# A change to a kernel

A Trainium2 kernel in raw Bass. Each change is traced through the code before it is run; then its result is given, and at the end why.

## The inputs

From the reference program:

~~~python
kernel_name = 'mk_xattn_seq_d2_seqx_r8_9a1179'
~~~

The reference program's inputs, by name, type and shape:

~~~text
x: float32 [4, 256, 256]
ctx_1024: float32 [4, 1601, 128]
mask_BxS2_bk0: bool [4, 1601]
L0_xattn_ln_q_g: float32 [256]
L0_xattn_ln_q_b: float32 [256]
L0_xattn_Wq: float32 [256, 1024]
L0_xattn_Wkv: float32 [128, 2048]
L0_xattn_Wo: float32 [1024, 256]
L0_xattn_attn_gate: float32 [1]
L0_xattn_ln_ff_g: float32 [256]
L0_xattn_ln_ff_b: float32 [256]
L0_xattn_W1: float32 [256, 1024]
L0_xattn_W2: float32 [1024, 256]
L0_xattn_ff_gate: float32 [1]
L1_xattn_W_mem: float32 [256, 128]
L1_xattn_W_gate: float32 [256, 512]
L1_xattn_b_gate: float32 [256]
L1_xattn_norm_w: float32 [256]
~~~

## The kernel

This version passes the check below. Parts that the changes do not touch are left out, as marked.

~~~python
import concourse.bass as bass
from concourse import mybir
from contextlib import ExitStack
F32 = mybir.dt.float32
F32R = mybir.dt.float32r
U8 = mybir.dt.uint8
ACT = mybir.ActivationFunctionType
ALU = mybir.AluOpType
AX = mybir.AxisListType
P = 128
BIG = 2.0 ** 100
RECIPROCAL_PARTS = 4
PAIRS = 8
KEY_GROUPS = 7
SCORE_STEPS = 8
AHEAD = {"S": PAIRS, "M": PAIRS, "N": PAIRS, "R": PAIRS, "K": PAIRS, "L": PAIRS, "U": PAIRS, "A": PAIRS, "D": PAIRS, "E": PAIRS,
# ... lines 17 to 20 left out
def items(words):
    return [(w[0],) + tuple(int(n) for n in w.split(".")[1:]) for w in words.split()]
# ... lines 23 to 44 left out
def cross_attention_kernel(nc, x, media, media_mask, ln_q_g, ln_q_b, Wq, Wkv, Wo, attn_gate,
                           ln_ff_g, ln_ff_b, W1, W2, ff_gate, W_mem, W_gate, b_gate, norm_w, out):
    BATCH, TOK, DIM = x.shape
    KEYS, MED = media.shape[1:]
    INNER = Wq.shape[1]
    FF = W1.shape[1]
    HD = 64
    QT = TOK // P
    DT = DIM // P
    FT = FF // P
    KT = -(-KEYS // P)
    TAIL = KEYS - (KT - 1) * P
    GROUPS = -(-KT // 2)
    KPAD = KEYS + KEYS % 2
    assert QT == 2 and DT == 2 and MED == P and TOK == 256 and KT % 2 == 1
    CHUNKS = [(0, 402), (402, 802), (802, 1202), (1202, KPAD)]
    NCH = len(CHUNKS)
    HALVES = [(0, 802), (802, KEYS)]
    LN_EPS, RMS_EPS = 1e-5, 1e-6
# ... lines 64 to 68 left out
    ABANKS = 4
    BODY = body_order()
    FIRST = first_order(BODY)
    LAST = [i for i in BODY if i[1] < AHEAD[i[0]]]
# ... lines 73 to 76 left out
        for item in BODY:
# ... lines 78 to 83 left out
    BANK = side_banks()
# ... lines 85 to 90 left out
        for item in order:
# ... lines 92 to 102 left out
    out_v = out.rearrange("b (t p) d -> b p t d", p=P)
    media_full = media[:, 0:(KT - 1) * P, :].rearrange("b (t p) e -> b p t e", p=P)
    media_tail = media[:, (KT - 1) * P:KEYS, :]
    LANES = 2
    assert BATCH % LANES == 0
    with ExitStack() as ctx:
        phase = ExitStack()
        def sb(name, shape, dt=F32):
            return ctx.enter_context(nc.sbuf_tensor(name, shape, dt))
        def ph(name, shape, dt=F32):
            return phase.enter_context(nc.sbuf_tensor(name, shape, dt))
        def sem(name):
            return ctx.enter_context(nc.semaphore(name))
        ident = sb("ident", [P, P])
        ones = sb("ones", [P, P])
        mhalf = sb("mhalf", [P, QT])
# ... lines 119 to 139 stand in the diff
        normrows = ph("normrows", [4 * DT, P])
# ... lines 141 to 147 stand in the diff
        acc = ph("acc", [P, 2, 2, TOK])
        mx = ph("mx", [P, QT, 2, NCH])
        m4 = ph("m4", [P, QT, 2])
        negl = ph("negl", [P, QT, 2, HD], F32R)
# ... lines 152 to 157 stand in the diff
        wm = ph("wm", [P, DT, MED])
        bgate = ph("bgate", [1, DIM])
        wg = ph("wg", [P, 2 * DT, DIM])
        wmt = ph("wmt", [MED, DIM])
        w2 = ph("w2", [P, FT, DIM])
        normw = ph("normw", [P, DIM])
        nat1 = ph("nat1", [P, KT, MED])
# ... lines 165 to 175 stand in the diff
        uts = lanes("t_u", [MED, TOK])
        cxs = lanes("t_cx", [P, QT, DIM])
        cts = lanes("t_ct", [P, DT, TOK])
        gate_s = lanes("t_gate", [P, QT, DIM])
        fuseds = lanes("t_fused", [P, QT, DIM])
        squares = lanes("t_square", [P, QT, DIM])
        ress = lanes("t_res", [P, QT, DIM])
        l1top = lanes("t_top", [P, 2])
        l1max = lanes("t_max", [P, QT])
        l1den = lanes("t_den", [P, QT])
        l1rec = lanes("t_rec", [P, QT])
        l1sum = lanes("t_sum", [P, QT])
        ctx.enter_context(phase)
        psum = ctx.enter_context(nc.psum_tensor("psum", [P, 4096], F32))
# ... lines 190 to 197 stand in the diff
               "t_full": TUNITS, "w_full": 1, "g_full": PAIRS // 2, "k_full": NCH * PAIRS, "v_full": GROUPS * PAIRS // 2,
               "m_full": 2 * SCORE_STEPS * PAIRS, "r_full": PAIRS, "s_full": 2 * GROUPS * PAIRS, "ad_full": PAIRS,
# ... lines 200 to 203 left out
               "q_lo": PAIRS // 2, "mt_in": TUNITS, "rec_ready": RECIPROCAL_PARTS * PAIRS, "ot_ready": PAIRS,
               "x1_ready": 1, "mt_mixed": 2, "mt_lo": 2, "inv_ready": 1, "qs_ready": 1, "var_ready": 1, "z_ready": 1,
# ... lines 206 to 223 stand in the diff
        def emptied(eng, b, item):
            kind, n = item[0], item[1]
# ... lines 226 to 243 left out
        def split_mm(dst, parts):
            for n, (a, m) in enumerate(parts):
                mm = nc.tensor.matmul(dst, a, m, start=(n == 0), stop=(n == len(parts) - 1))
            return mm
        def rows_of(t):
            return P if t < KT - 1 else TAIL
        def turned(u):
            return u * TURN * P, min((u + 1) * TURN * P, KEYS)
# ... lines 252 to 259 stand in the diff
            sp.dma_start(nat0[0:TAIL, KT - 1, :], media_tail[0, :, :]).then_inc(S["media_in"], 16)
            for i, row in enumerate((ln_q_g, ln_q_b, ln_ff_g, ln_ff_b)):
                sp.dma_start(normrows[i * DT:(i + 1) * DT, :], row.rearrange("(t p) -> t p", p=P))\
                    .then_inc(S["norms_in"], 16)
            sp.dma_start(raw_kv, Wkv).then_inc(S["kv_in"], 16)
            sp.dma_start(wq[:, :, :], Wq.rearrange("(t p) n -> p t n", p=P)).then_inc(S["wq_in"], 16)
# ... lines 266 to 286 left out
            ):
                sp.dma_start(dst, src).then_inc(S["gate_weights_in"], 16)
            for dst, src in (
                (w1[:, :, :], W1.rearrange("(t p) n -> p t n", p=P)),
                (w2[:, :, :], W2.rearrange("(t p) n -> p t n", p=P)),
# ... lines 292 to 298 stand in the diff
                        .then_inc(S["media_in", lane], 16)
# ... lines 300 to 309 stand in the diff
            pool.wait_ge(S["identity"], 1)
            nc.gpsimd.affine_select(out=ident[:, :], in_=ident[:, :], compare_op=ALU.not_equal, fill=1.0,
# ... lines 312 to 314 left out
            def reciprocal_root(lane, done):
                nc.gpsimd.tensor_tensor(rstd[:, lane, :], var[:, lane, :], mhalf[:, :], ALU.pow).then_inc(S[done], 1)
            def sums(b, next_batch):
                for j in range(PAIRS):
# ... lines 319 to 327 left out
                            .then_inc(S["acc_done"], 1)
# ... lines 329 to 349 stand in the diff
                    nc.scalar.copy(norms[:, :, :], score_set[0][:, 0:4 * DT].rearrange("p (a t) -> p a t", a=4))\
                        .then_inc(S["norms_ready"], 1)
                    act.wait_ge(S["norms_ready"], 1)
                for item in order:
                    kind, n = item[0], item[1]
                    if order is FIRST and item == ("T", 1, 0):
# ... lines 356 to 361 stand in the diff
                        c0, c1 = HALVES[item[2]]
                        upto(act, "mt_mixed", b, 2 * n + item[2] + 1)
                        nc.scalar.copy(mt_hi[:, c0:c1], mt[:, c0:c1]).then_inc(S["mt_hi"], 1)
# ... lines 365 to 409 left out
            nc.scalar.activation(gates[:, :], gates[:, :], ACT.Tanh).then_inc(S["gates_ready"], 1)
# ... lines 411 to 442 stand in the diff
                    nc.scalar.activation(gms_hi[lane][:, :], lane_bank[lane][3][:, 0:TOK], ACT.Copy, scale=L1_SCALE)\
                        .then_inc(S["gm_hi_ready", lane], 1)
                for t in range(QT):
                    for lane in range(LANES):
                        need(act, ("l1_max", lane), it, QT, t + 1)
                        nc.scalar.activation(p1s[lane][:, t, 0:KEYS], lane_psum[lane][:, 0:KEYS], ACT.Exp,
                                             bias=l1max[lane][:, t:t + 1],
                                             accum_out=l1den[lane][:, t:t + 1]).then_inc(S["l1_exp", lane], 1)
                for lane in range(LANES):
                    for u in range(0, GROUPS, 2):
# ... lines 453 to 455 left out
                        nc.scalar.copy(pts[lane][0:r, 2 * u:2 * u + w, :],
                                       lane_bank[lane][u % 4][0:r, 0:w * TOK].rearrange("p (t q) -> p t q", t=w))\
                            .then_inc(S["pt_act", lane], 1)
                for lane in range(LANES):
                    need(act, ("u_psum", lane), it, 1, 1)
                    nc.scalar.copy(uts[lane][:, :], lane_bank[lane][3][:, 0:TOK]).then_inc(S["u_ready", lane], 1)
                for lane in range(LANES):
# ... lines 463 to 481 stand in the diff
            nc.vector.memset(negl[:, :, :, HD // 2:HD].bitcast(F32), 1.0 / 32)
            nc.vector.memset(mt_hi[:, KEYS:KPAD].bitcast(F32), 0.0)
            nc.vector.memset(mt_lo[:, KEYS:KPAD].bitcast(F32), 0.0).then_inc(S["consts"], 1)
# ... lines 485 to 490 stand in the diff
                    steps[0] += 1
                    instruction.then_inc(S["attention_step"], 1)
                    upto(dve, "attention_step", b, PER["attention_step"] + steps[0])
                for item in order:
                    kind, n = item[0], item[1]
                    if order is FIRST and item == ("C", 1):
                        for i, (lo, hi) in enumerate(((wk_lo, wk_hi), (wv_lo, wv_hi))):
# ... lines 498 to 503 stand in the diff
                        for t in range(QT):
# ... lines 505 to 602 left out
                    elif kind == "H":
# ... lines 604 to 608 left out
                        last.then_inc(S["x1_ready"], 1)
                assert steps[0] in (0, PER["attention_step"]), steps[0]
            attention(-1, FIRST)
            dve.wait_ge(S["x_in"], 32 * (BATCH - 1))
            dve.wait_ge(S["gates_ready"], 1)
            for b in range(BATCH - 1):
# ... lines 615 to 670 stand in the diff
                    for u in range(1, GROUPS, 2):
                        need(dve, ("pt_psum", lane), it, GROUPS, u + 1)
                        nc.vector.tensor_copy(pts[lane][:, 2 * u:2 * u + 2, :],
                                              lane_bank[lane][u % 4].rearrange("p (t q) -> p t q", t=2))\
# ... lines 675 to 706 stand in the diff
            HEAD_ROWS = (slice(0, HD), slice(HD, P))
            pe.wait_ge(S["identity"], 3)
            def transpose_tokens(dst, src):
                for t in range(DT):
                    for q in range(QT):
# ... lines 712 to 717 stand in the diff
                    nc.tensor.transpose(score_set[0][:, 0:4 * DT], normrows[:, :], ident[0:4 * DT, 0:4 * DT])\
                        .then_inc(S["norms_psum"], 1)
                held = IN_FIRST if order is FIRST else IN_BODY if order is BODY else IN_LAST
                for item in order:
# ... lines 722 to 810 left out
                    elif kind == "A":
                        if n % 2 == 0:
                            upto(pe, "v_in", b, (n // 2 + 1) * GROUPS)
                        for t in range(KT):
# ... lines 815 to 818 left out
                            for h in range(2):
                                d0 = (n % 2) * P + h * HD
                                mm(bank[h * HD:(h + 1) * HD, 0:TOK], v[0:r, (n // 2) % 2, t, d0:d0 + HD],
# ... lines 822 to 835 stand in the diff
                            last = mm(bank[h * HD:(h + 1) * HD, TOK:2 * TOK], ones[:, 0:HD],
# ... lines 837 to 842 stand in the diff
                                last = mm(bank[:, t * DIM:(t + 1) * DIM], ot[:, i, t * P:(t + 1) * P], wo[:, i, :],
# ... lines 844 to 846 left out
            pe.wait_ge(S["weights_in"], 16 * 3)
# ... lines 848 to 897 stand in the diff
                        if t == 0:
                            pe.wait_ge(S["pad_ready", lane], 1)
                        q = slice(t * P, (t + 1) * P)
                        hi, lo = mts_hi[lane], mts_lo[lane]
                        for c0 in range(0, KPAD, 512):
                            c1 = min(c0 + 512, KPAD)
# ... lines 904 to 930 left out
                for lane in range(LANES):
# ... lines 932 to 935 left out
                    last.then_inc(S["ctx_psum", lane], 1)
                for lane in range(LANES):
                    need(pe, ("ctx_ready", lane), it, 1, 1)
                    transpose_tokens(lane_bank[lane][2], cxs[lane]).then_inc(S["ct_psum", lane], 1)
                for lane in range(LANES):
                    need(pe, ("ct_ready", lane), it, 1, 1)
# ... lines 942 to 952 stand in the diff
def kernel(**inputs):
# ... lines 954 to 968 left out
~~~

## The check

Each version is built for the chip and then run in the instruction-level simulator with its race detector on. The run must end, and the outputs must be finite and agree with the reference within bounds. A version can fail by a data race, a semaphore race, a deadlock, NaN or inf, wrong values, a read of memory that it has not written, or a refusal by the build. The simulator fills memory that was never written with NaN and refuses most reads of bytes that still belong to an earlier tile. The race detector takes semaphore waits and drains, with what follows from them, as order. Queue order serves between TensorE's matmuls and transposes, except in the row-tile case below; on another engine it does not order a compute instruction's write after an earlier compute instruction's read, whatever the distance. It also counts as data races, when nothing orders them, two engines on one PSUM bank and 32-partition quadrant, reads included; two matmuls from different row tiles of one tiling mode into one bank and quadrant; and two Pool instructions in which different Q7 cores both read or both write the same 16 partitions, the cores being counted from each operand's start partition. A wait on an engine's compute instruction covers its earlier compute instructions. Most reads of SBUF or PSUM bytes last written under another tensor's name are refused, padding included.

## Change 1, to the kernel above

~~~diff
--- before.py
+++ after.py
@@ -119,21 +119,20 @@
         norms = sb("norms", [P, 4, DT])
         gates = sb("gates", [P, 2])
         xs = sb("xs", [P, BATCH, QT, DIM])
-        stat = sb("stat", [P, LANES, QT, 6])
-        mv = sb("mv", [P, LANES, QT, 2])
-        var = sb("var", [P, LANES, QT])
-        rstd = sb("rstd", [P, LANES, QT])
+        stat = sb("stat", [P, BATCH, QT, 6])
+        mv = sb("mv", [P, BATCH, QT, 2])
+        var = sb("var", [P, BATCH, QT])
+        rstd = sb("rstd", [P, BATCH, QT])
         nat0 = sb("nat0", [P, KT, MED])
         wk_hi, wk_lo = ph("wk_hi", [P, INNER], F32R), ph("wk_lo", [P, INNER], F32R)
         wv_hi, wv_lo = ph("wv_hi", [P, INNER], F32R), ph("wv_lo", [P, INNER], F32R)
         mt_hi, mt_lo = ph("mt_hi", [MED, KPAD], F32R), ph("mt_lo", [MED, KPAD], F32R)
         mt = ph("mt", [MED, KEYS])
         wq = ph("wq", [P, DT, INNER])
-        wo = ph("wo", [P, PAIRS, DIM])
+        mask8 = ph("mask8", [P, BATCH, KEYS], U8)
         k_hi, k_lo = ph("k_hi", [P, 2, KPAD], F32R), ph("k_lo", [P, 2, KPAD], F32R)
         q_hi, q_lo = ph("q_hi", [P, PAIRS, TOK], F32R), ph("q_lo", [P, PAIRS, TOK], F32R)
         maskrow = ph("maskrow", [P, KPAD], F32R)
-        mask8 = ph("mask8", [P, BATCH, KEYS], U8)
         inv8 = ph("inv8", [P, KEYS], U8)
         msum = ph("msum", [P, 6])
         qs = ph("qs", [P, 1])
@@ -141,7 +140,6 @@
         identr = ph("identr", [P, P], F32R)
         z = ph("z", [P, QT, DIM])
         zt = ph("zt", [P, DT, TOK])
-        ot = ph("ot", [P, PAIRS, TOK])
         v = ph("v", [P, 2, KT, 2 * P])
         ring = ph("ring", [P, GROUPS, 2, 2, TOK])
         raw_kv = ring[:, 0:2, :, :, :].rearrange("p g h i q -> p (g h i q)")
@@ -152,6 +150,8 @@
         nm = ph("nm", [P, TOK], F32R)
         od = ph("od", [P, 2 * TOK])
         rec = ph("rec", [P, TOK])
+        wo = ph("wo", [P, PAIRS, DIM])
+        ot = ph("ot", [P, PAIRS, TOK])
         phase.close()
         w1 = ph("w1", [P, DT, FF])
         raw_wg = ph("raw_wg", [P, DT, 2 * DIM])
@@ -165,11 +165,10 @@
         nats = [nat0, nat1]
         def lanes(name, shape, dt=F32):
             return [ph(f"{name}{lane}", shape, dt) for lane in range(LANES)]
+        zs = [ph(f"t_z{i}", [P, QT, DIM]) for i in range(BATCH)]
+        zts = [ph(f"t_zt{i}", [P, DT, TOK]) for i in range(BATCH)]
+        gts = lanes("t_gelu", [P, FT, TOK])
         mts_hi, mts_lo = lanes("t_mt_hi", [MED, KPAD], F32R), lanes("t_mt_lo", [MED, KPAD], F32R)
-        zs = lanes("t_z", [P, QT, DIM])
-        zts = lanes("t_zt", [P, DT, TOK])
-        gts = lanes("t_gelu", [P, FT, TOK])
-        x2s = lanes("t_x2", [P, QT, DIM])
         gms_hi, gms_lo = lanes("t_gm_hi", [MED, TOK], F32R), lanes("t_gm_lo", [MED, TOK], F32R)
         p1s = lanes("t_p1", [P, QT, KPAD])
         pts = lanes("t_pt", [P, KT, TOK])
@@ -190,8 +189,12 @@
         score_set = [psum[:, 1024 * i:1024 * (i + 1)] for i in range(2)]
         aux = [psum[:, 512 * i:512 * (i + 1)] for i in range(4, 8)]
         aux_pair = [psum[:, 1024 * i:1024 * (i + 1)].rearrange("p (h n) -> p h n", h=2) for i in (2, 3)]
-        wide = psum[:, 0:1024]
-        wide_next = psum[:, 1024:1536]
+        gate_psum, wmt_psum = psum[:, 1024:2048], psum[:, 512:768]
+        turn_psum = [psum[:, 0:512], psum[:, 512:1024]]
+        hidden_psum = [psum[:, 0:1024], psum[:, 1024:2048]]
+        spare = [i for i in range(ABANKS) if i not in (BANK["O", 0], BANK["A", PAIRS - 1])]
+        turn_psum += [aux[spare[0]], aux[spare[0]]]
+        ff2_psum = aux[spare[1]]
         lane_psum = [psum[:, 2048 * lane:2048 * (lane + 1)] for lane in range(LANES)]
         lane_bank = [[lane_psum[lane][:, 512 * i:512 * (i + 1)] for i in range(4)] for lane in range(LANES)]
         PER = {"media_in": 32,
@@ -206,18 +209,17 @@
                "maskrow_ready": 1, "attention_step": 7,
                "acc_done": (GROUPS - 2) * PAIRS, "acc_folded": PAIRS, "acc_ready": PAIRS, "rstd_ready": 1}
         NAMES = list(PER) + """norms_in norms_psum norms_ready kv_in wq_in weights_in consts identity kv_hi kv_split
-            gates_ready gate_weights_in wmt_psum wmt_ready late_weights_in x0_in x_in mask0_in tail_step""".split()
-        LANE_NAMES = """media_in media_t_psum media_hi media_lo pad_ready var_ready rstd_ready z_ready zt_psum zt_ready
-            ff1_psum gelu_ready ff2_psum x2_ready x2t_psum x2t_ready gm_psum gm_hi_ready gm_lo_ready l1_scores
-            l1_max l1_exp pt_psum pt_act pt_dve u_psum u_ready ctx_psum ctx_ready ct_psum ct_ready gate_psum
+            gates_ready gate_weights_in wmt_psum wmt_ready late_weights_in ff_var ff_rstd ff_z ff_turned ff_zt ff_hidden ff_gelu ff_out x2_ready x0_in x_in mask0_in tail_step""".split()
+        LANE_NAMES = """media_in media_t_psum media_hi media_lo pad_ready x2t_psum x2t_ready gm_psum gm_hi_ready gm_lo_ready
+            l1_scores l1_max l1_exp pt_psum pt_act pt_dve u_psum u_ready ctx_psum ctx_ready ct_psum ct_ready gate_psum
             gate_ready fused_ready square_ready ssq_ready rms_ready out_ready out_stored""".split()
         S = {n: sem("s_" + n) for n in NAMES}
         S.update({(n, lane): sem(f"s_{n}_{lane}") for n in LANE_NAMES for lane in range(LANES)})
-        TAIL_STEPS = 7 * LANES
-        START = {(n, lane): by for n, by in (("u_psum", 1), ("gate_ready", 1), ("out_stored", 16))
-                 for lane in range(LANES)}
-        def need(eng, name, b, per, k):
-            eng.wait_ge(S[name], b * per + (k + START.get(name, 0)))
+        TAIL_STEPS = 3 * LANES
+        ROUNDS = BATCH // LANES
+        def need(eng, name, it, per, k):
+            if it * per + k > 0:
+                eng.wait_ge(S[name], it * per + k)
         def upto(eng, name, b, k):
             if b * PER[name] + k > 0:
                 eng.wait_ge(S[name], b * PER[name] + k)
@@ -252,8 +254,6 @@
         block = ctx.enter_context(nc.Block())
         @block.sync
         def _(sp):
-            for name, value in START.items():
-                sp.sem_inc(S[name], value)
             sp.dma_start(xs[:, 0, :, :], x_v[0, :, :, :]).then_inc(S["x0_in"], 16)
             sp.dma_start(mask8[:, 0, :], media_mask[0:1, :].broadcast_to([P, KEYS])).then_inc(S["mask0_in"], 16)
             sp.dma_start(nat0[:, 0:KT - 1, :], media_full[0, :, :, :]).then_inc(S["media_in"], 16)
@@ -292,7 +292,7 @@
                 (normw[:, :], norm_w.rearrange("(a n) -> a n", a=1).broadcast_to([P, DIM])),
             ):
                 sp.dma_start(dst, src).then_inc(S["late_weights_in"], 16)
-            with sp.Fori(0, BATCH // LANES) as it:
+            for it in range(ROUNDS):
                 for lane in range(LANES):
                     need(sp, ("u_psum", lane), it, 1, 0)
                     sp.dma_start(nats[lane][:, 0:KT - 1, :], media_full[it * LANES + lane, :, :, :])\
@@ -300,10 +300,12 @@
                     sp.dma_start(nats[lane][0:TAIL, KT - 1, :], media_tail[it * LANES + lane, :, :])\
                         .then_inc(S["media_in", lane], 16)
                 for lane in range(LANES):
-                    need(sp, ("out_ready", lane), it, QT, QT)
-                    sp.dma_start(out_v[it * LANES + lane, :, :, :], ress[lane][:, :, :]).then_inc(S["out_stored", lane], 16)
+                    for t in range(QT):
+                        need(sp, ("out_ready", lane), it, QT, t + 1)
+                        sp.dma_start(out_v[it * LANES + lane, :, t, :], ress[lane][:, t, :])\
+                            .then_inc(S["out_stored", lane], 16)
             for lane in range(LANES):
-                sp.wait_ge(S["out_stored", lane], 16 * (BATCH // LANES) + START["out_stored", lane])
+                sp.wait_ge(S["out_stored", lane], 16 * QT * ROUNDS)
         @block.gpsimd
         def _(pool):
             nc.gpsimd.memset(ident[:, :], 0.0).then_inc(S["identity"], 1)
@@ -329,21 +331,46 @@
                     if next_batch and j == 3:
                         upto(pool, "var_ready", b, 2)
                         reciprocal_root(0, "rstd_ready")
+                    if not next_batch and j == 5:
+                        for i in range(BATCH - 1):
+                            pool.wait_ge(S["ff_var"], i + 1)
+                            reciprocal_root(i, "ff_rstd")
             upto(pool, "var_ready", 0, 1)
             reciprocal_root(0, "rstd_ready")
             sums(0, True)
             for b in range(1, BATCH - 1):
                 sums(b, True)
             sums(BATCH - 1, False)
-            with pool.Fori(0, BATCH // LANES) as it:
-                for lane in range(LANES):
-                    need(pool, ("var_ready", lane), it, 1, 1)
-                    reciprocal_root(lane, ("rstd_ready", lane))
+            pool.wait_ge(S["ff_var"], BATCH)
+            reciprocal_root(BATCH - 1, "ff_rstd")
+            for it in range(ROUNDS):
                 for lane in range(LANES):
                     need(pool, ("ssq_ready", lane), it, 1, 1)
                     reciprocal_root(lane, ("rms_ready", lane))
         @block.scalar
         def _(act):
+            def turned_in(i):
+                act.wait_ge(S["ff_turned"], i + 1)
+                for t in range(DT):
+                    last = nc.scalar.activation(zts[i][:, t, :], turn_psum[i][:, t * TOK:(t + 1) * TOK],
+                                                ACT.Identity, scale=norms[:, 2, t:t + 1], bias=norms[:, 3, t:t + 1])
+                last.then_inc(S["ff_zt"], 1)
+            def gelu(i, half):
+                act.wait_ge(S["ff_hidden"], 2 * i + half + 1)
+                if half == 0 and i >= LANES:
+                    act.wait_ge(S["ff_out"], i - LANES + 1)
+                nc.scalar.activation(gts[i % LANES][:, 4 * half:4 * half + 4, :],
+                                     hidden_psum[half].rearrange("p (c q) -> p c q", c=4), ACT.Gelu)\
+                    .then_inc(S["ff_gelu"], 1)
+            def finish(it, lane):
+                for t in range(QT):
+                    need(act, ("fused_ready", lane), it, QT, t + 1)
+                    nc.scalar.activation(squares[lane][:, t, :], fuseds[lane][:, t, :], ACT.Square,
+                                         accum_out=l1sum[lane][:, t:t + 1]).then_inc(S["square_ready", lane], 1)
+            def media_hi(it, lane):
+                for half, (c0, c1) in enumerate(((0, 1024), (1024, KEYS))):
+                    need(act, ("media_t_psum", lane), it, 2, half + 1)
+                    nc.scalar.copy(mts_hi[lane][:, c0:c1], lane_psum[lane][:, c0:c1]).then_inc(S["media_hi", lane], 1)
             def attention(b, order):
                 if order is FIRST:
                     act.wait_ge(S["norms_psum"], 1)
@@ -356,6 +383,12 @@
                         act.wait_ge(S["kv_in"], 16)
                         nc.scalar.copy(wk_hi[:, :], raw_kv[:, 0:INNER]).then_inc(S["kv_hi"], 1)
                         nc.scalar.copy(wv_hi[:, :], raw_kv[:, INNER:2 * INNER]).then_inc(S["kv_hi"], 1)
+                    if order is LAST and item == ("D", PAIRS - 1):
+                        turned_in(0)
+                        turned_in(1)
+                        act.wait_ge(S["wmt_psum"], 1)
+                        nc.scalar.copy(wg[:, :, :], gate_psum.rearrange("p (f n) -> p f n", f=2 * DT))\
+                            .then_inc(S["wmt_ready"], 1)
                     if kind in USES_BANK:
                         bank = aux[BANK[item]]
                     if kind == "P":
@@ -411,32 +444,33 @@
             for b in range(BATCH - 1):
                 attention(b, BODY)
             attention(BATCH - 1, LAST)
-            act.wait_ge(S["wmt_psum"], 1)
-            nc.scalar.copy(wg[:, :, :], wide.rearrange("p (f n) -> p f n", f=2 * DT))
-            nc.scalar.copy(wmt[:, :], wide_next[:, 0:DIM]).then_inc(S["wmt_ready"], 1)
-            act.wait_ge(S["x1_ready"], BATCH)
-            with act.Fori(0, BATCH // LANES) as it:
-                for lane in range(LANES):
-                    for half, (c0, c1) in enumerate(((0, 1024), (1024, KEYS))):
-                        need(act, ("media_t_psum", lane), it, 2, half + 1)
-                        nc.scalar.copy(mts_hi[lane][:, c0:c1], lane_psum[lane][:, c0:c1])\
-                            .then_inc(S["media_hi", lane], 1)
-                for lane in range(LANES):
-                    need(act, ("zt_psum", lane), it, 1, 1)
-                    for t in range(DT):
-                        last = nc.scalar.activation(zts[lane][:, t, :], lane_bank[lane][0][:, t * TOK:(t + 1) * TOK],
-                                                    ACT.Identity, scale=norms[:, 2, t:t + 1], bias=norms[:, 3, t:t + 1])
-                    last.then_inc(S["zt_ready", lane], 1)
-                for lane in range(LANES):
-                    for half in range(2):
-                        need(act, ("ff1_psum", lane), it, 2, half + 1)
-                        nc.scalar.activation(gts[lane][:, 4 * half:4 * half + 4, :],
-                                             lane_psum[lane][:, half * 1024:(half + 1) * 1024]
-                                             .rearrange("p (c q) -> p c q", c=4),
-                                             ACT.Gelu).then_inc(S["gelu_ready", lane], 1)
+            gelu(0, 0)
+            gelu(0, 1)
+            gelu(1, 0)
+            gelu(1, 1)
+            turned_in(2)
+            gelu(2, 0)
+            gelu(2, 1)
+            turned_in(3)
+            gelu(3, 0)
+            gelu(3, 1)
+            act.wait_ge(S["wmt_psum"], 2)
+            nc.scalar.copy(wmt[:, :], wmt_psum).then_inc(S["wmt_ready"], 1)
+            for it in range(ROUNDS):
+                for lane in range(LANES):
+                    if it:
+                        for t in range(QT):
+                            need(act, ("gate_psum", lane), it - 1, QT, t + 1)
+                            nc.scalar.activation(gate_s[lane][:, t, :], lane_bank[lane][3][:, t * DIM:(t + 1) * DIM],
+                                                 ACT.Tanh, scale=0.5).then_inc(S["gate_ready", lane], 1)
+                for lane in range(LANES):
+                    media_hi(it, lane)
+                    if it:
+                        finish(it - 1, lane)
                 for lane in range(LANES):
                     need(act, ("x2t_psum", lane), it, 1, 1)
-                    nc.scalar.copy(zts[lane][:, :, :], lane_bank[lane][2].rearrange("p (t q) -> p t q", t=DT))\
+                    nc.scalar.copy(zts[it * LANES + lane][:, :, :],
+                                   lane_bank[lane][2].rearrange("p (t q) -> p t q", t=DT))\
                         .then_inc(S["x2t_ready", lane], 1)
                 for lane in range(LANES):
                     need(act, ("gm_psum", lane), it, 1, 1)
@@ -463,19 +497,15 @@
                     need(act, ("ct_psum", lane), it, 1, 1)
                     nc.scalar.copy(cts[lane][:, :, :], lane_bank[lane][2].rearrange("p (t q) -> p t q", t=DT))\
                         .then_inc(S["ct_ready", lane], 1)
-                for lane in range(LANES):
-                    need(act, ("gate_psum", lane), it, 1, 1)
-                    nc.scalar.activation(gate_s[lane][:, :, :], lane_bank[lane][3].rearrange("p (t d) -> p t d", t=QT),
+            for lane in range(LANES):
+                for t in range(QT):
+                    need(act, ("gate_psum", lane), ROUNDS - 1, QT, t + 1)
+                    nc.scalar.activation(gate_s[lane][:, t, :], lane_bank[lane][3][:, t * DIM:(t + 1) * DIM],
                                          ACT.Tanh, scale=0.5).then_inc(S["gate_ready", lane], 1)
-                for lane in range(LANES):
-                    need(act, ("fused_ready", lane), it, 1, 1)
-                    for t in range(QT):
-                        last = nc.scalar.activation(squares[lane][:, t, :], fuseds[lane][:, t, :], ACT.Square,
-                                                    accum_out=l1sum[lane][:, t:t + 1])
-                    last.then_inc(S["square_ready", lane], 1)
+                finish(ROUNDS - 1, lane)
         @block.vector
         def _(dve):
-            steps = [0]
+            steps = [0, 0]
             nc.vector.memset(ones[:, :], 1.0)
             nc.vector.memset(maskrow[0:32, :].bitcast(F32), 1.0 / 32)
             nc.vector.memset(maskrow[64:96, :].bitcast(F32), 1.0 / 32)
@@ -485,6 +515,56 @@
             dve.wait_ge(S["identity"], 3)
             nc.vector.tensor_copy(identr[:, :], ident[:, :]).then_inc(S["consts"], 1)
             dve.wait_ge(S["x0_in"], 16)
+            def tail_step(instruction):
+                steps[1] += 1
+                instruction.then_inc(S["tail_step"], 1)
+                dve.wait_ge(S["tail_step"], steps[1])
+            def statistics(i):
+                for t in range(QT):
+                    last = nc.vector.bn_stats(stat[:, i, t, :], xs[:, i, t, :])
+                tail_step(last)
+                nc.vector.memset(var[:, i, :], 0.0)
+                for t in range(QT):
+                    last = nc.vector.bn_aggr(mv[:, i, t, :], stat[:, i, t, :])
+                tail_step(last)
+                nc.vector.tensor_scalar(var[:, i, :], mv[:, i, :, 1], LN_EPS, None, ALU.add).then_inc(S["ff_var"], 1)
+            def normalised(i):
+                dve.wait_ge(S["ff_rstd"], i + 1)
+                for t in range(QT):
+                    last = nc.vector.tensor_scalar(zs[i][:, t, :], xs[:, i, t, :], mv[:, i, t, 0:1],
+                                                   rstd[:, i, t:t + 1], ALU.subtract, ALU.mult)
+                last.then_inc(S["ff_z"], 1)
+            def ff_sum(i):
+                dve.wait_ge(S["ff_out"], i + 1)
+                for t in range(QT):
+                    last = nc.vector.scalar_tensor_tensor(xs[:, i, t, :], ff2_psum[:, t * DIM:(t + 1) * DIM],
+                                                          gates[:, 1:2], xs[:, i, t, :], ALU.mult, ALU.add)
+                last.then_inc(S["x2_ready"], 1)
+            def media_lo(it, lane):
+                for half, (c0, c1) in enumerate(((0, 1024), (1024, KEYS))):
+                    need(dve, ("media_hi", lane), it, 2, half + 1)
+                    nc.vector.tensor_tensor(mts_lo[lane][:, c0:c1], lane_psum[lane][:, c0:c1],
+                                            mts_hi[lane][:, c0:c1].bitcast(F32), ALU.subtract)\
+                        .then_inc(S["media_lo", lane], 1)
+            def fuse(it, lane):
+                for t in range(QT):
+                    need(dve, ("gate_ready", lane), it, QT, t + 1)
+                    tail_step(nc.vector.scalar_tensor_tensor(fuseds[lane][:, t, :], gate_s[lane][:, t, :], 1.0,
+                                                             cxs[lane][:, t, :], ALU.add, ALU.mult))
+                    nc.vector.scalar_tensor_tensor(fuseds[lane][:, t, :], fuseds[lane][:, t, :], 0.5,
+                                                   xs[:, it * LANES + lane, t, :], ALU.mult, ALU.add)\
+                        .then_inc(S["fused_ready", lane], 1)
+            def mean_square(it, lane):
+                need(dve, ("square_ready", lane), it, QT, QT)
+                nc.vector.tensor_scalar(var[:, lane, :], l1sum[lane][:, :], 1.0 / DIM, RMS_EPS, ALU.mult, ALU.add)\
+                    .then_inc(S["ssq_ready", lane], 1)
+            def result(it, lane):
+                need(dve, ("rms_ready", lane), it, 1, 1)
+                need(dve, ("out_stored", lane), it, 16 * QT, 0)
+                for t in range(QT):
+                    nc.vector.scalar_tensor_tensor(ress[lane][:, t, :], fuseds[lane][:, t, :],
+                                                   rstd[:, lane, t:t + 1], normw[:, :],
+                                                   ALU.mult, ALU.mult).then_inc(S["out_ready", lane], 1)
             def attention(b, order):
                 steps[0] = 0
                 def step(instruction):
@@ -498,6 +578,13 @@
                             dve.wait_ge(S["kv_hi"], i + 1)
                             nc.vector.tensor_tensor(lo[:, :], raw_kv[:, i * INNER:(i + 1) * INNER],
                                                     hi[:, :].bitcast(F32), ALU.subtract).then_inc(S["kv_split"], 1)
+                    if order is LAST and item == ("U", 5):
+                        upto(dve, "x1_ready", 0, BATCH - 1)
+                        for i in range(BATCH - 1):
+                            statistics(i)
+                    if order is LAST and item == ("S", PAIRS - 1, 0):
+                        for i in range(BATCH - 1):
+                            normalised(i)
                     if kind in USES_BANK:
                         bank = aux[BANK[item]]
                     if kind == "X":
@@ -615,56 +702,40 @@
                 attention(b, BODY)
             attention(BATCH - 1, LAST)
             dve.wait_ge(S["x1_ready"], BATCH)
+            statistics(BATCH - 1)
             for lane in range(LANES):
                 nc.vector.memset(mts_hi[lane][:, KEYS:KPAD].bitcast(F32), 0.0)
                 nc.vector.memset(mts_lo[lane][:, KEYS:KPAD].bitcast(F32), 0.0).then_inc(S["pad_ready", lane], 1)
-            with dve.Fori(0, BATCH // LANES) as it:
-                steps[0] = 0
-                def step(instruction):
-                    steps[0] += 1
-                    instruction.then_inc(S["tail_step"], 1)
-                    dve.wait_ge(S["tail_step"], it * TAIL_STEPS + steps[0])
-                for lane in range(LANES):
-                    for t in range(QT):
-                        last = nc.vector.bn_stats(stat[:, lane, t, :], xs[:, it * LANES + lane, t, :])
-                    step(last)
-                    nc.vector.memset(var[:, lane, :], 0.0)
-                    for t in range(QT):
-                        last = nc.vector.bn_aggr(mv[:, lane, t, :], stat[:, lane, t, :])
-                    step(last)
-                    nc.vector.tensor_scalar(var[:, lane, :], mv[:, lane, :, 1], LN_EPS, None, ALU.add)\
-                        .then_inc(S["var_ready", lane], 1)
-                for lane in range(LANES):
-                    need(dve, ("rstd_ready", lane), it, 1, 1)
-                    for t in range(QT):
-                        last = nc.vector.tensor_scalar(zs[lane][:, t, :], xs[:, it * LANES + lane, t, :],
-                                                       mv[:, lane, t, 0:1], rstd[:, lane, t:t + 1],
-                                                       ALU.subtract, ALU.mult)
-                    last.then_inc(S["z_ready", lane], 1)
-                for half, (c0, c1) in enumerate(((0, 1024), (1024, KEYS))):
+            normalised(BATCH - 1)
+            ff_sum(0)
+            ff_sum(1)
+            ff_sum(2)
+            for it in range(ROUNDS):
+                if it:
                     for lane in range(LANES):
-                        need(dve, ("media_hi", lane), it, 2, half + 1)
-                        nc.vector.tensor_tensor(mts_lo[lane][:, c0:c1], lane_psum[lane][:, c0:c1],
-                                                mts_hi[lane][:, c0:c1].bitcast(F32), ALU.subtract)\
-                            .then_inc(S["media_lo", lane], 1)
-                for lane in range(LANES):
-                    for t in range(QT):
-                        need(dve, ("ff2_psum", lane), it, QT, t + 1)
-                        last = nc.vector.scalar_tensor_tensor(
-                            x2s[lane][:, t, :], lane_bank[lane][t][:, 0:DIM], gates[:, 1:2],
-                            xs[:, it * LANES + lane, t, :], ALU.mult, ALU.add)
-                    last.then_inc(S["x2_ready", lane], 1)
+                        fuse(it - 1, lane)
+                media_lo(it, 0)
+                if it == 0:
+                    ff_sum(3)
+                media_lo(it, 1)
+                if it:
+                    for lane in range(LANES):
+                        mean_square(it - 1, lane)
                 for lane in range(LANES):
                     need(dve, ("gm_hi_ready", lane), it, 1, 1)
                     nc.vector.scalar_tensor_tensor(gms_lo[lane][:, :], lane_bank[lane][3][:, 0:TOK], L1_SCALE,
                                                    gms_hi[lane][:, :].bitcast(F32), ALU.mult, ALU.subtract)\
                         .then_inc(S["gm_lo_ready", lane], 1)
+                if it:
+                    dve.wait_ge(S["late_weights_in"], 16 * 3)
+                    for lane in range(LANES):
+                        result(it - 1, lane)
                 for t in range(QT):
                     for lane in range(LANES):
                         for half, (c0, c1) in enumerate(((0, 1024), (1024, KEYS))):
                             need(dve, ("l1_scores", lane), it, 2 * QT, 2 * t + half + 1)
                             last = nc.vector.reduce_max(l1top[lane][:, half:half + 1], lane_psum[lane][:, c0:c1], axis=AX.X)
-                        step(last)
+                        tail_step(last)
                         nc.vector.tensor_scalar(l1max[lane][:, t:t + 1], l1top[lane][:, 0:1], l1top[lane][:, 1:2], -1.0,
                                                 ALU.max, ALU.mult).then_inc(S["l1_max", lane], 1)
                 for lane in range(LANES):
@@ -675,32 +746,16 @@
                             .then_inc(S["pt_dve", lane], 1)
                 for lane in range(LANES):
                     need(dve, ("l1_exp", lane), it, QT, QT)
-                    step(nc.vector.reciprocal(l1rec[lane][:, :], l1den[lane][:, :]))
+                    tail_step(nc.vector.reciprocal(l1rec[lane][:, :], l1den[lane][:, :]))
                     need(dve, ("ctx_psum", lane), it, 1, 1)
                     for t in range(QT):
                         last = nc.vector.tensor_scalar(cxs[lane][:, t, :], lane_bank[lane][1][:, t * DIM:(t + 1) * DIM],
                                                        l1rec[lane][:, t:t + 1], None, ALU.mult)
                     last.then_inc(S["ctx_ready", lane], 1)
-                for lane in range(LANES):
-                    gate, fused = gate_s[lane][:, :, :], fuseds[lane][:, :, :]
-                    need(dve, ("gate_ready", lane), it, 1, 1)
-                    step(nc.vector.tensor_scalar(gate, gate, 0.5, 0.5, ALU.mult, ALU.add))
-                    step(nc.vector.tensor_tensor(fused, gate, cxs[lane][:, :, :], ALU.mult))
-                    nc.vector.tensor_tensor(fused, fused, x2s[lane][:, :, :], ALU.add).then_inc(S["fused_ready", lane], 1)
-                for lane in range(LANES):
-                    need(dve, ("square_ready", lane), it, 1, 1)
-                    nc.vector.tensor_scalar(var[:, lane, :], l1sum[lane][:, :], 1.0 / DIM, RMS_EPS, ALU.mult, ALU.add)\
-                        .then_inc(S["ssq_ready", lane], 1)
-                for lane in range(LANES):
-                    need(dve, ("rms_ready", lane), it, 1, 1)
-                    if lane == 0:
-                        dve.wait_ge(S["late_weights_in"], 16 * 3)
-                    need(dve, ("out_stored", lane), it, 16, 0)
-                    for t in range(QT):
-                        nc.vector.scalar_tensor_tensor(ress[lane][:, t, :], fuseds[lane][:, t, :],
-                                                       rstd[:, lane, t:t + 1], normw[:, :],
-                                                       ALU.mult, ALU.mult).then_inc(S["out_ready", lane], 1)
-            assert steps[0] == TAIL_STEPS, steps[0]
+            for lane in range(LANES):
+                fuse(ROUNDS - 1, lane)
+                mean_square(ROUNDS - 1, lane)
+                result(ROUNDS - 1, lane)
         @block.tensor
         def _(pe):
             mm = nc.tensor.matmul
@@ -712,6 +767,63 @@
                         last = nc.tensor.transpose(dst[:, t * TOK + q * P:t * TOK + (q + 1) * P],
                                                    src[:, q, t * P:(t + 1) * P], ident[:, :])
                 return last
+            def turn_z(i):
+                pe.wait_ge(S["ff_z"], i + 1)
+                if i >= 2:
+                    pe.wait_ge(S["ff_zt"], i)
+                transpose_tokens(turn_psum[i], zs[i]).then_inc(S["ff_turned"], 1)
+            def turn_gate_weights():
+                pe.wait_ge(S["gate_weights_in"], 16 * 3)
+                for f in range(2 * DT):
+                    for t in range(DT):
+                        last = nc.tensor.transpose(gate_psum[:, f * DIM + t * P:f * DIM + (t + 1) * P],
+                                                   raw_wg[:, t, f * P:(f + 1) * P], ident[:, :])
+                last.then_inc(S["wmt_psum"], 1)
+            def hidden(i, half):
+                pe.wait_ge(S["ff_zt"], i + 1)
+                if i == 0:
+                    pe.wait_ge(S["late_weights_in"], 16 * 3)
+                    if half == 0:
+                        pe.wait_ge(S["ff_zt"], 2)
+                    else:
+                        pe.wait_ge(S["wmt_ready"], 1)
+                else:
+                    pe.wait_ge(S["ff_gelu"], 2 * (i - 1) + half + 1)
+                for f in range(4 * half, 4 * half + 4):
+                    for t in range(DT):
+                        last = mm(hidden_psum[half][:, (f % 4) * TOK:(f % 4 + 1) * TOK], w1[:, t, f * P:(f + 1) * P],
+                                  zts[i][:, t, :], start=(t == 0), stop=(t == DT - 1))
+                last.then_inc(S["ff_hidden"], 1)
+            def ff_out(i):
+                if i:
+                    pe.wait_ge(S["x2_ready"], i)
+                for t in range(QT):
+                    for f in range(FT):
+                        if t == 0 and f % 4 == 0:
+                            pe.wait_ge(S["ff_gelu"], 2 * i + f // 4 + 1)
+                        last = mm(ff2_psum[:, t * DIM:(t + 1) * DIM], gts[i % LANES][:, f, t * P:(t + 1) * P],
+                                  w2[:, f, :], start=(f == 0), stop=(f == FT - 1))
+                last.then_inc(S["ff_out"], 1)
+            def turn_media(it, lane):
+                need(pe, ("media_in", lane), it, 32, 32)
+                for t in range(KT):
+                    if t == 8:
+                        need(pe, ("gate_ready", lane), it, QT, 0)
+                    r = rows_of(t)
+                    last = nc.tensor.transpose(lane_psum[lane][:, t * P:t * P + r], nats[lane][0:r, t, :],
+                                               ident[0:r, 0:r])
+                    if t in (7, KT - 1):
+                        last.then_inc(S["media_t_psum", lane], 1)
+            def turn_x2(it, lane):
+                pe.wait_ge(S["x2_ready"], it * LANES + lane + 1)
+                need(pe, ("media_lo", lane), it, 2, 2)
+                transpose_tokens(lane_bank[lane][2], xs[:, it * LANES + lane, :, :]).then_inc(S["x2t_psum", lane], 1)
+            def turned_memory(it, lane):
+                need(pe, ("x2t_ready", lane), it, 1, 1)
+                for t in range(DT):
+                    last = mm(lane_bank[lane][3][:, 0:TOK], wm[:, t, :], zts[it * LANES + lane][:, t, :],
+                              start=(t == 0), stop=(t == DT - 1))
+                last.then_inc(S["gm_psum", lane], 1)
             def attention(b, order):
                 if order is FIRST:
                     pe.wait_ge(S["norms_in"], 16 * 4)
@@ -822,14 +934,10 @@
                                    ring[0:r, g, h, i, :], start=(t == 0), stop=(t == KT - 1))
                     elif kind == "D":
                         if order is LAST and n == PAIRS - 1:
-                            pe.wait_ge(S["gate_weights_in"], 16 * 3)
-                            for f in range(2 * DT):
-                                for t in range(DT):
-                                    nc.tensor.transpose(wide[:, f * DIM + t * P:f * DIM + (t + 1) * P],
-                                                        raw_wg[:, t, f * P:(f + 1) * P], ident[:, :])
-                            for t in range(DT):
-                                last = nc.tensor.transpose(wide_next[:, t * P:(t + 1) * P], wm[:, t, :], ident[:, :])
-                            last.then_inc(S["wmt_psum"], 1)
+                            turn_z(0)
+                            turn_z(1)
+                            turn_gate_weights()
+                            hidden(0, 0)
                         upto(pe, "acc_ready", b, n + 1)
                         bank = aux[BANK[("A", n)]]
                         for h in range(2):
@@ -837,6 +945,9 @@
                                       acc[:, h, 0, :], start=True, stop=True)
                         last.then_inc(S["ad_full"], 1)
                     elif kind == "O":
+                        if order is LAST:
+                            hidden(0, 1)
+                            hidden(1, 0)
                         upto(pe, "ot_ready", b, PAIRS)
                         for t in range(QT):
                             for i in range(PAIRS):
@@ -848,50 +959,32 @@
             for b in range(BATCH - 1):
                 attention(b, BODY)
             attention(BATCH - 1, LAST)
-            pe.wait_ge(S["wmt_ready"], 1)
-            pe.wait_ge(S["x1_ready"], BATCH)
-            with pe.Fori(0, BATCH // LANES) as it:
-                for lane in range(LANES):
-                    need(pe, ("gate_ready", lane), it, 1, 0)
-                    need(pe, ("media_in", lane), it, 32, 32)
-                    for t in range(KT):
-                        r = rows_of(t)
-                        last = nc.tensor.transpose(lane_psum[lane][:, t * P:t * P + r], nats[lane][0:r, t, :],
-                                                   ident[0:r, 0:r])
-                        if t in (7, KT - 1):
-                            last.then_inc(S["media_t_psum", lane], 1)
-                for lane in range(LANES):
-                    need(pe, ("z_ready", lane), it, 1, 1)
-                    need(pe, ("media_lo", lane), it, 2, 1)
-                    transpose_tokens(lane_bank[lane][0], zs[lane]).then_inc(S["zt_psum", lane], 1)
-                pe.wait_ge(S["late_weights_in"], 16 * 3)
-                for lane in range(LANES):
-                    need(pe, ("zt_ready", lane), it, 1, 1)
-                    for f in range(FT):
-                        if f == FT // 2:
-                            need(pe, ("media_lo", lane), it, 2, 2)
-                        for t in range(DT):
-                            last = mm(lane_psum[lane][:, f * TOK:(f + 1) * TOK], w1[:, t, f * P:(f + 1) * P],
-                                      zts[lane][:, t, :], start=(t == 0), stop=(t == DT - 1))
-                        if f % 4 == 3:
-                            last.then_inc(S["ff1_psum", lane], 1)
-                for lane in range(LANES):
-                    for t in range(QT):
-                        for f in range(FT):
-                            if t == 0 and f % 4 == 0:
-                                need(pe, ("gelu_ready", lane), it, 2, f // 4 + 1)
-                            last = mm(lane_bank[lane][t][:, 0:DIM], gts[lane][:, f, t * P:(t + 1) * P],
-                                      w2[:, f, :], start=(f == 0), stop=(f == FT - 1))
-                        last.then_inc(S["ff2_psum", lane], 1)
-                for lane in range(LANES):
-                    need(pe, ("x2_ready", lane), it, 1, 1)
-                    transpose_tokens(lane_bank[lane][2], x2s[lane]).then_inc(S["x2t_psum", lane], 1)
-                for lane in range(LANES):
-                    need(pe, ("x2t_ready", lane), it, 1, 1)
-                    for t in range(DT):
-                        last = mm(lane_bank[lane][3][:, 0:TOK], wm[:, t, :], zts[lane][:, t, :],
-                                  start=(t == 0), stop=(t == DT - 1))
-                    last.then_inc(S["gm_psum", lane], 1)
+            hidden(1, 1)
+            ff_out(0)
+            turn_z(2)
+            hidden(2, 0)
+            hidden(2, 1)
+            ff_out(1)
+            turn_z(3)
+            hidden(3, 0)
+            hidden(3, 1)
+            ff_out(2)
+            pe.wait_ge(S["ff_gelu"], 2 * BATCH)
+            for t in range(DT):
+                last = nc.tensor.transpose(wmt_psum[:, t * P:(t + 1) * P], wm[:, t, :], ident[:, :])
+            last.then_inc(S["wmt_psum"], 1)
+            ff_out(3)
+            pe.wait_ge(S["wmt_ready"], 2)
+            for it in range(ROUNDS):
+                for lane in range(LANES):
+                    if it == 0 and lane == 1:
+                        pe.wait_ge(S["x2_ready"], BATCH)
+                        pe.wait_ge(S["ff_zt"], BATCH)
+                    turn_media(it, lane)
+                for lane in range(LANES):
+                    turn_x2(it, lane)
+                for lane in range(LANES):
+                    turned_memory(it, lane)
                 for t in range(QT):
                     for lane in range(LANES):
                         need(pe, *((("l1_exp", lane), it, QT, t) if t else (("gm_lo_ready", lane), it, 1, 1)))
@@ -942,11 +1035,11 @@
                     for q in range(QT):
                         dst = lane_bank[lane][3][:, q * DIM:(q + 1) * DIM]
                         for t in range(DT):
-                            mm(dst, zts[lane][:, t, q * P:(q + 1) * P], wg[:, t, :], start=(t == 0), stop=False)
+                            mm(dst, zts[it * LANES + lane][:, t, q * P:(q + 1) * P], wg[:, t, :],
+                               start=(t == 0), stop=False)
                         for t in range(DT):
                             mm(dst, cts[lane][:, t, q * P:(q + 1) * P], wg[:, DT + t, :], start=False, stop=False)
-                        last = mm(dst, ones[0:1, :], bgate[:, :], start=False, stop=True)
-                    last.then_inc(S["gate_psum", lane], 1)
+                        mm(dst, ones[0:1, :], bgate[:, :], start=False, stop=True).then_inc(S["gate_psum", lane], 1)
 _INS = ['x', 'ctx_1024', 'mask_BxS2_bk0', 'L0_xattn_ln_q_g', 'L0_xattn_ln_q_b', 'L0_xattn_Wq', 'L0_xattn_Wkv',
         'L0_xattn_Wo', 'L0_xattn_attn_gate', 'L0_xattn_ln_ff_g', 'L0_xattn_ln_ff_b', 'L0_xattn_W1', 'L0_xattn_W2',
         'L0_xattn_ff_gate', 'L1_xattn_W_mem', 'L1_xattn_W_gate', 'L1_xattn_b_gate', 'L1_xattn_norm_w']
~~~

### Trace

1. Hunks in the diff's order.
   - Allocations: `stat`, `mv`, `var`, `rstd` go from LANES to BATCH; `mask8` moves up; `wo` and `ot` move to the end of phase one; `zs` and `zts` become one per batch, placed before `mts_*`; `x2s` goes.
   - PSUM names: `gate_psum` (banks 2-3), `wmt_psum` (bank 1), `turn_psum` (banks 0, 1 and a spare aux bank), `hidden_psum` (banks 0-1 and 2-3), `ff2_psum` (a spare aux bank).
   - Semaphores: `ff_*` and `x2_ready` become global; START and its `sem_inc` go; `need` skips zero waits.
   - SP: Python loop over `it`; output stored per `t`.
   - Pool: feed-forward roots after j == 5 and after the last sums; tail only does the RMS root.
   - Activation, Vector, TensorE: feed-forward moved into LAST and after it; the tail's end for round it-1 is interleaved into round it.

2. Sizes. `body` calls such as `turned_in(3)`, and `pe.wait_ge(S["ff_gelu"], 2 * BATCH)` against eight `gelu` calls, give BATCH = 4, so ROUNDS = 2. INNER is 1024 (8 pairs of 128), DIM 256, FT 8. CHUNKS and the pad memset point to KEYS = 1601, KPAD = 1602, KT = 13.

3. Do `zs` and `zts` land on live phase-one bytes? Phase two per partition: w1 to 8192, raw_wg 12288, wm 13312, bgate 14336, wg 18432, wmt 19456, w2 27648, normw 28672, nat1 35328, zs 43520, zts 51712, gts 68096. Phase one, about: wk/wv to 16384, mt_hi/mt_lo to 29200, mt 35604, wq 43796, mask8 50200, k_hi 63016, k_lo 75832. So zs covers the tail of mt and wq; zts 0-1 cover a little of wq and mask8; zts 3 reaches k_hi; gts covers k_hi and k_lo. The zs writes sit at ("S", 7, 0) on Vector, the zts writes at D7, the gelu writes after LAST. By those places projections are probably over; the exact attention waits are in left-out lines. `wo` and `ot`, which O still reads, end near 186352, beyond anything written that early. No conflict is visible.

4. PSUM in LAST. At D7, PE does `turn_z(0)` into bank 0, `turn_z(1)` into bank 1, gate weights into banks 2-3, then `hidden(0, 0)` into banks 0-1. That last one waits for `ff_zt` 2, after Activation has read both turns. `hidden(0, 1)` waits for `wmt_ready` 1, after the copy out of banks 2-3. `hidden(1, 0)` waits for `ff_gelu` 1. Each write is behind its reader.

5. Can PE's wait in O starve? `hidden(1, 0)` stands before O's matmuls and needs `gelu(0, 0)`, which Activation runs after its LAST. Activation needs `ff_hidden` 1, given at PE's D7. Nothing printed makes Activation wait on O inside LAST, since x1 is written on Vector. That closes as far as the lines go.

6. Feed-forward after LAST: `ff_out(0)` waits for `ff_gelu` 1 and 2; `ff_out(1)` waits for `x2_ready` 1. `turn_z(3)` waits for `ff_zt` 3, so its shared spare bank has been read. The wmt transposes wait for `ff_gelu` 8, so bank 1 is free. PE then waits for `wmt_ready` 2. For lane 1 it waits for `x2_ready` 4, which Vector gives in `ff_sum(3)` between the two `media_lo(0, ...)` calls; that needs `ff_out` 4, already issued. Round 0 can advance.

7. Statistics storage: `mean_square` writes `var[:, lane, :]` after Vector has waited for `ff_rstd` 4, so Pool's older read is over. Pool's next write of `rstd` is behind `ssq_ready`, which covers Vector's older reads. The order holds.

8. Now the interleaved rounds. Vector, with it = 0, never calls `result`. In it = 1 it runs `fuse(0, 0)`, `fuse(0, 1)`, `media_lo(1, 0)`, `media_lo(1, 1)`, `mean_square(0, lane)`, the gm_lo lines, and only then `result(0, lane)`, the one place that increments `out_ready`. Which thing does `media_lo(1, 0)` need? `need(dve, ("media_hi", lane), it, 2, half + 1)` is `media_hi` >= 3.

9. `media_hi` 3 comes from Activation's `media_hi(1, 0)`, which waits for `media_t_psum` >= 3. That comes from PE's `turn_media(1, 0)`, whose first line `need(pe, ("media_in", lane), it, 32, 32)` waits for 64. Each lane gets 32 per round from the two media DMAs, so 64 requires SP's second round of loads.

10. SP's program: round 0 issues the media loads for batches 0 and 1, then for lane 0, t = 0 runs `need(sp, ("out_ready", lane), it, QT, t + 1)`, a wait for `out_ready` >= 1, before any round-1 load. The loads for it = 1 stand at the top of the next trip of the same Python loop, so they follow all four round-0 stores. Is there another issuer of media for the tail? The only printed `media_in` lane increments are these two DMAs, and the hunk lines with their context are contiguous here.

11. Follow the circle. SP waits for `out_ready` 1 from `result(0, 0)`. Vector has `media_lo(1, 0)` ahead of `result(0, 0)` and waits for `media_hi` 3. Activation waits for `media_t_psum` 3. PE waits for `media_in` 64. SP holds that load. The engines run their own instruction streams, which the Trainium skill's architecture page says meet only through semaphores, so none can step past its wait. In the version before, Vector finished round it's result before round it+1's media work, so SP's order was harmless.

12. Can anything else raise a value? `out_ready` begins at 0, and `need` with it = 0, k = 1 emits a real wait. `gate_ready`, `fused_ready` and `square_ready` bring no `out_ready` while `result(0, lane)` stands behind `media_lo(1, 0)` on Vector. The round-0 stores are never issued.

13. Weighing: the early memory reuse and bank reuse depend partly on left-out lines and show no fault. The circle in steps 8 to 11 holds on every schedule, and no earlier fault is seen. The forecast is a hang in the tail at the passage from round 0 to round 1.

Verdict before the run: it deadlocks (chance of passing: 3 in 100).

### Result

The version failed with a data race.

~~~text
PsumBankConflict: PSUM bank conflict (core 0): Activation READ(psum) and the earlier PE WRITE(psum) both use PSUM bank 3, partitions 0-31, and nothing orders them: the earlier instruction is PE instruction #6344 and engine Activation is only synchronized with PE instructions through #6340.
Prior Instruction I-11682 :  PE Matmult out=[dt.float32@psum_set+1792:[[4096, 128], [1, 256]]] in=[dt.float32@wg_set+768:[[1024, 128], [1, 256]], dt.float32@t_ct0_set+384:[[512, 128], [1, 128]]] start_tensor_calc=False stop_tensor_calc=False tile_size=(128, 128) tile_position=(0, 0) 
Current Instruction I-1886 : ACT Activation wait:S[s_gate_psum_0]>=1 out=[dt.float32@t_gate0_set:[[512, 128], [1, 256]]] in=[dt.float32@psum_set+1536:[[4096, 128], [1, 256]], 0, 0.5, 0] func=ActivationFunctionType.Tanh  update:S[s_gate_ready_0]++1
~~~

## Trying a fix

The message: Activation's Tanh reads `lane_bank[0][3]`, bank 3 columns 0 to 255, after `gate_psum` >= 1, while PE #6344 writes at 1792, columns 256 to 511 of that bank. Each `q` takes five matmuls, so the increment for `q` = 0 is #6340 and #6344 is the fourth for `q` = 1. The change moved the increment inside the `q` loop and let Activation wait for `t + 1`: disjoint columns, one bank. Both gate reads need `gate_psum` at QT beyond earlier rounds; fixing the waits keeps the per-half `gate_ready`. The circle of steps 8 to 11 also stands, hidden by this earlier race: SP must issue round 1's loads before waiting for round 0's `out_ready`. A separate store loop supplies that for ROUNDS = 2.

~~~diff
--- before.py
+++ after.py
@@ -300,4 +300,5 @@
                     sp.dma_start(nats[lane][0:TAIL, KT - 1, :], media_tail[it * LANES + lane, :, :])\
                         .then_inc(S["media_in", lane], 16)
+            for it in range(ROUNDS):
                 for lane in range(LANES):
                     for t in range(QT):
@@ -461,5 +462,5 @@
                     if it:
                         for t in range(QT):
-                            need(act, ("gate_psum", lane), it - 1, QT, t + 1)
+                            need(act, ("gate_psum", lane), it - 1, QT, QT)
                             nc.scalar.activation(gate_s[lane][:, t, :], lane_bank[lane][3][:, t * DIM:(t + 1) * DIM],
                                                  ACT.Tanh, scale=0.5).then_inc(S["gate_ready", lane], 1)
@@ -500,5 +501,5 @@
             for lane in range(LANES):
                 for t in range(QT):
-                    need(act, ("gate_psum", lane), ROUNDS - 1, QT, t + 1)
+                    need(act, ("gate_psum", lane), ROUNDS - 1, QT, QT)
                     nc.scalar.activation(gate_s[lane][:, t, :], lane_bank[lane][3][:, t * DIM:(t + 1) * DIM],
                                          ACT.Tanh, scale=0.5).then_inc(S["gate_ready", lane], 1)
~~~

Activation now waits for `gate_psum` 2 and 4, so its reads are behind all ten gate matmuls of the lane. SP's second loads wait only for `u_psum` 1, which PE gives in round 0, and the stores follow. `out_stored` still reaches 32 before `result(1, lane)` and 64 at the end. With three rounds the split loops could block, but ROUNDS is 2. The remaining risk is an unseen fault in round 1, which has not run yet. Chance of passing: 85 in 100.

The patched version passed the check.

The run confirms that both waits and the split store loop together let round 1 finish; the patched version was not run on a chip. It cures the fault, since every gate matmul of a lane precedes its Tanh. It gives up the overlap of the first half's Tanh with the second half's matmuls; the per-half `gate_ready` stays. No run tested the store loop alone, so the hang is shown by the code, not by a run. The sentence on three rounds is wrong: there the last loads wait for `u_psum` 2, which round 1 gives, and `result(0, lane)` in that round needs no store, so the split loops do not block. Four rounds would block: the last loads need `u_psum` 3 from round 2, where `result(1, lane)` waits for `out_stored` 32 and SP has not reached its stores. That PE raises `u_psum` once per round rests on left-out lines.

## Why change 1 failed

The deciding rule, in the stated check and on the Trainium skill's PSUM page, is order by bank and quadrant, not by address. The earlier kernel incremented once, after both halves, and waited for that.

A run on a chip could go wrong too: the PSUM page measures a TensorE write against a ScalarE read, disjoint columns included, as `PSUM_COLLISION`, with mostly wrong read data when the streams overlap.

The second fault's rule is that a circle of waits has no first step: a program that issues a load after a wait hangs if the awaited increment needs that load.

The trace in hindsight. No step visited the gate matmul hunk; step 1 does not list the move of `.then_inc(S["gate_psum", lane], 1)` into the `q` loop. Step 13 then says "no earlier fault is seen", but one was there to see: the printed `need(act, ("gate_psum", lane), it - 1, QT, t + 1)`, beside `lane_bank[lane][3][:, t * DIM:(t + 1) * DIM]`, showed a wait for half of one bank. That read precedes `media_hi(1, 0)` on Activation, so it is met before the hang. The verdict was right that the version fails and wrong on how it fails in the check.

Step 3 also places writes too broadly. Only `normalised(0)` to `normalised(2)` stand at ("S", 7, 0) and only `turned_in(0)` and `turned_in(1)` at D7; `normalised(3)`, `turned_in(2)` and `turned_in(3)` come after LAST. This does not bear on either fault.

The circle in steps 8 to 11 follows from the code, but the failing run stopped before it. The patched version lacks it, since SP issues both rounds of media loads before its first wait for `out_ready`.

Step 2 infers KEYS = 1601 from CHUNKS and the memset over `KEYS:KPAD`, but the input list prints it: `ctx_1024` is [4, 1601, 128], `KEYS, MED = media.shape[1:]` takes KEYS from that shape, and KT = 13 follows.

To carry over. When one completion signal is split into one per part, check whether the parts share a PSUM bank and quadrant: a consumer of the first part on another engine can then overlap the producer of the next, even at disjoint columns, unless another wait orders them.
